# A change to a kernel

A Trainium2 kernel in raw Bass for eight cores. Each change is traced through the code before it is run; then its result is given, and at the end why.

## The inputs

From the reference program:

~~~python
kernel_name = 'mk_dlrm_tower_d1_rec_r8_d5b4e5'
~~~

The reference program's inputs, by name, type and shape, before any split over the cores:

~~~text
dense_ctx: float32 [2048, 16]
ids: int32 [2048, 32]
tbl_0: float32 [1000, 32]
tbl_1: float32 [1000, 32]
tbl_2: float32 [1000, 32]
tbl_3: float32 [125000, 32]
tbl_4: float32 [1000, 32]
tbl_5: float32 [125000, 32]
tbl_6: float32 [1000, 32]
tbl_7: float32 [12500, 32]
tbl_8: float32 [1000, 32]
tbl_9: float32 [125000, 32]
tbl_10: float32 [12500, 32]
tbl_11: float32 [12500, 32]
tbl_12: float32 [125000, 32]
tbl_13: float32 [1000, 32]
tbl_14: float32 [12500, 32]
tbl_15: float32 [125000, 32]
tbl_16: float32 [125000, 32]
tbl_17: float32 [12500, 32]
tbl_18: float32 [1250, 32]
tbl_19: float32 [125000, 32]
tbl_20: float32 [1250, 32]
tbl_21: float32 [12500, 32]
tbl_22: float32 [12500, 32]
tbl_23: float32 [1000, 32]
tbl_24: float32 [1250, 32]
tbl_25: float32 [1250, 32]
tbl_26: float32 [1000, 32]
tbl_27: float32 [1250, 32]
tbl_28: float32 [1000, 32]
tbl_29: float32 [1000, 32]
tbl_30: float32 [1250, 32]
tbl_31: float32 [1000, 32]
W_top1: float32 [145, 512]
b_top1: float32 [512]
W_top2: float32 [512, 256]
b_top2: float32 [256]
W_top3: float32 [256, 1]
L0_rec_W0: float32 [128, 1024]
L0_rec_b0: float32 [128]
L0_rec_W1: float32 [128, 2048]
L0_rec_b1: float32 [128]
L0_rec_W2: float32 [1, 2048]
L0_rec_b2: float32 [1]
~~~

## The kernel

This version passes the check below. Parts that the changes do not touch are left out, as marked.

~~~python
import numpy as np
import concourse.bass as bass
from concourse import mybir
from contextlib import ExitStack
F32 = mybir.dt.float32
F32R = mybir.dt.float32r
I32 = mybir.dt.int32
ALU = mybir.AluOpType
ACT = mybir.ActivationFunctionType
AX = mybir.AxisListType
CORES = 8
B, F, D = 2048 // CORES, 32, 32
O = 128
H = O // 2
DENSE, HID1, HID2 = 16, 512, 256
T = 512
SB = T // D
NQ = B // SB
QUAD = 4
NK = NQ // QUAD
REP = 128 // F
ROT_PAIRS = F // REP // 2
GATHERS = SB * F // 128
SHIFT_S, SHIFT_HALF = 4, F // 2
SHIFT0 = [t % 4 + SHIFT_HALF * (t // 4) for t in range(2 * ROT_PAIRS)]
ROT = 2 * ROT_PAIRS
W0_TILES, W1_TILES, W2_TILES = 4, 16, QUAD
W1_SPLIT = W1_TILES // 2 + 2
AHEAD = 2
PICKS = 2 + ROT // 2
LAYER1 = [("L1", u, half, 0) for u in range(ROT_PAIRS) for half in range(2)]
STREAM = LAYER1[0:4] + [("L0", 0, 0, 2)] + LAYER1[4:6] + [("L0", 1, 0, 2)] + LAYER1[6:8]
FIRST_STREAM = (LAYER1[0:4] + [("L0", 0, 0, 1), ("L0", 1, 0, 1)] + LAYER1[4:6] + [("L0", 0, 0, 2)] + LAYER1[6:8]
                + [("L0", 1, 0, 2)])
def forms_of(entry):
    kind, u, half, _ = entry
    return "split" if kind == "L1" and half == 1 and u >= 1 else "whole"
P_RING, PART_RING = 8, 4
X_RING, XG_RING, XQ_RING, XREP_RING, DIRECT_RING = 3, 4, 3, 2, 3
LOW_BACK = 2
AT_Z0, AT_Z1 = 3, 6
AT_H1LO, AT_DIRECT = 7, 7
AT_V = 7
AT_X_MAIN = {**{(q, 9): q + AHEAD for q in range(1, NQ - AHEAD)}, (0, 6): 1, (0, 11): 2}
AT_FIRST_Z0 = 7
Z2_PRODUCT, Z2_SUM, Z2_OUT = (1, 3), (1, 5), (1, 6)
WARM_UP = 10
TOP_LOAD_STEP = 2
XS_AT = {0: [3], 1: [6], 3: [8], 4: [9], 5: [10, 11], 6: [12], 7: [13], 8: [14], 9: [15]}
XS_LATE = {0: [4, 5], 1: [7]}
XQ_AT = {1: [0, 1, 2, 3, 4, 5], 2: [6, 7], 4: [8], 5: [9], 6: [10, 11], 7: [12], 8: [13], 9: [14], 10: [15]}
def gather_after(q, g):
    if q < QUAD:
        return None if q < 3 else 1 + g // 2
    n = (q - QUAD) * GATHERS + g
    return 2 + 7 * n // 8 if q < 2 * QUAD else 20 + 2 * (n - QUAD * GATHERS)
TO_HID1, TO_HID2, TO_Y = [(13, 9), (14, 1), (14, 2), (14, 3)], (15, 3), (15, 5)
HID1_OUT, HID2_OUT, Y_OUT = {(14, 3): (0, 1), (14, 7): (2, 3)}, (15, 6), (15, 7)
MLP_BLOCKS = [(0, 3 * QUAD * SB), (3 * QUAD * SB, B)]
LAST_B = MLP_BLOCKS[-1][1] - MLP_BLOCKS[-1][0]
class Slot:
    def __init__(self, entry, step, at):
        self.kind, self.u, self.half, ahead = entry
        self.split = forms_of(entry) == "split"
        self.step, self.at = step, at
        self.q = step + ahead
def all_slots():
    slots = [Slot(e, -1, u) for u, e in enumerate([("L0", 0, 0, 1), ("L0", 1, 0, 1)])]
    for q in range(NQ):
        stream = FIRST_STREAM if q == 0 else STREAM if q + AHEAD < NQ else LAYER1
        slots += [Slot(e, q, at) for at, e in enumerate(stream)]
    part = 0
    for n, x in enumerate(slots):
        x.n = n + 1
        part += x.split
        x.part = part
    return slots
SLOTS = all_slots()
STEPS = {q: [x for x in SLOTS if x.step == q] for q in range(-1, NQ)}
PARTS = [x for x in SLOTS if x.split]
FIRST_L1 = next(x.n for x in SLOTS if x.kind == "L1")
def slot_of(kind, q, u, half=0):
    return next(x for x in SLOTS if (x.kind, x.q, x.u, x.half) == (kind, q, u, half))
def last_of(kind, q):
    return [x for x in SLOTS if (x.kind, x.q) == (kind, q)][-1]
def windows(xs, q, first, rows):
    return bass.AP(tensor=xs.tensor, offset=xs.offset + (2 * F * q + first) * T,
                   ap=[[T, F], [SHIFT_S * T, REP], [1, rows * T]])
def scratch_rows(xs, q, n):
    return bass.AP(tensor=xs.tensor, offset=xs.offset + 2 * F * q * T + GATHERS * D * n,
                   ap=[[T, F], [F * T, 2], [1, GATHERS * D]])
def px_unit(q):
    return q if q < QUAD else QUAD - 1 + q // QUAD
def last_chunk(unit):
    return unit if unit < QUAD else QUAD * (unit - QUAD + 2) - 1
PX_AT = {(0, 5): 1, (0, 10): 2, (1, 6): 3, **{(QUAD * k - AHEAD, 8): QUAD - 1 + k for k in range(1, NK)}}
def build(nc, table, ids, dense_ctx, w0_d, w0x_d, w1_d, w2_d, bias_d, ones_d, pick_d,
          W_top1, b_top1, W_top2, b_top2, W_top3, out):
    ctx = ExitStack()
    with ctx:
        def sb(name, shape, dt=F32):
            return ctx.enter_context(nc.sbuf_tensor(name, shape, dt))
        def ps(name, shape):
            return ctx.enter_context(nc.psum_tensor(name, shape, F32))
        def sem(name):
            return ctx.enter_context(nc.semaphore(name))
        xs = nc.dram_tensor("x_scratch", (NQ, 2 * F, T), F32).ap()
        ids_t = sb("ids_t", [128, NQ * GATHERS + 1], I32)
        idx, base = ids_t[:, 0:NQ * GATHERS], ids_t[:, NQ * GATHERS:NQ * GATHERS + 1]
        XG = sb("XG", [128, XG_RING, GATHERS * D])
        XQ, XQrot = sb("XQ", [128, XQ_RING, T]), sb("XQrot", [128, T])
        xrep = sb("xrep", [128, XREP_RING, T])
        xrot = sb("xrot", [128, X_RING, ROT, T])
# ... lines 114 to 116 left out
        P = sb("P", [128, P_RING, 2, T])
        Phi, Plo = sb("Phi", [128, PART_RING, 2, T], F32R), sb("Plo", [128, PART_RING, 2, T], F32R)
        PX = sb("PX", [128, T])
# ... lines 120 to 123 left out
        Qp = sb("Qp", [128, T])
# ... lines 125 to 128 left out
        w0x_sum, w0x_low = sb("w0x_sum", [128, 4, 128]), sb("w0x_low", [128, 2, 128])
        W0xhi, W0xmix = sb("W0xhi", [128, 4, 128], F32R), sb("W0xmix", [128, 2, 128], F32R)
        W0f, W1f = sb("W0f", [128, W0_TILES, 128]), sb("W1f", [128, W1_TILES, 128])
        split_tiles = W1_TILES - W1_SPLIT
        W1hi, W1lo = sb("W1hi", [128, split_tiles, 128], F32R), sb("W1lo", [128, split_tiles, 128], F32R)
        W2hi, W2lo = sb("W2hi", [128, W2_TILES, 128], F32R), sb("W2lo", [128, W2_TILES, 128], F32R)
# ... lines 135 to 143 left out
        bt2_row, wt3_row = (w0x[0:n, r, 0:2, :].rearrange("p q n -> p (q n)") for r, n in ((0, 1), (1, LAST_B)))
        y, hid2_last = xrep[0:1, 0, 0:MLP_BLOCKS[0][1]], xrep[0:LAST_B, 1, 0:HID2]
        w0a, w0b = (hid1[:, 2 * n:2 * n + 2, :].rearrange("p k n -> p (k n)").rearrange("p (t n) -> p t n", n=128)
                    for n in range(2))
        w2 = hid2[:, :, :].rearrange("p k n -> p (k n)").rearrange("p (t n) -> p t n", n=128)
        pick = P[:, P_RING - 1, :, :].rearrange("p t n -> p (t n)").rearrange("p (k n) -> p k n", n=128)
        first_banks, last_banks = ps("first_banks", [128, 4, T]), ps("last_banks", [128, 4, T])
        pz1, pV = first_banks[:, 0:2, :], first_banks[:, 2:4, :]
        pz0, pM = last_banks[:, 0:2, :], last_banks[:, 2:4, :]
        def picked(k):
            banks, k = (first_banks, k) if k < QUAD else (last_banks, k - QUAD)
            return banks[:, :, GATHERS * D * k:GATHERS * D * k + GATHERS * D]
        def by_blocks(a):
            return a.rearrange("p (n c) -> p n c", n=REP)
        idx_loaded, idx_ready = sem("idx_loaded"), sem("idx_ready")
        w0_loaded, w0x_loaded, w2_loaded, bias_loaded = (sem("w0_loaded"), sem("w0x_loaded"), sem("w2_loaded"),
                                                         sem("bias_loaded"))
        top_loaded, w1f_loaded = sem("top_loaded"), sem("w1f_loaded")
        w2f_loaded, pick_loaded = sem("w2f_loaded"), sem("pick_loaded")
        pick_done, copied_a, copied_v, h_spread = (sem("pick_done"), sem("copied_a"), sem("copied_v"),
                                                   sem("h_spread"))
        w0_sum, w_hi, w_low_rows, w_lo, z2m_zero = (sem("w0_sum"), sem("w_hi"), sem("w_low_rows"), sem("w_lo"),
                                                    sem("z2m_zero"))
        xg_gathered = [sem(f"xg_gathered{r}") for r in range(XG_RING)]
        xs_written = [sem(f"xs_written{r}") for r in range(XG_RING)]
        xq_loaded = [sem(f"xq_loaded{r}") for r in range(XQ_RING)]
        xqrot_loaded = sem("xqrot_loaded")
        xrep_loaded = [sem(f"xrep_loaded{r}") for r in range(XREP_RING)]
        early_loaded = [sem(f"early_loaded{r}") for r in range(X_RING)]
        across_loaded = {q: sem(f"across_loaded{q}") for q in (1, 2)}
        late_loaded = [sem(f"late_loaded{r}") for r in range(X_RING)]
        h_made = sem("h_made")
        h_loaded = [sem(f"h_loaded{r}") for r in range(2)]
        made = sem("made")
        hi_ready, lo_ready, main_done = sem("hi_ready"), sem("lo_ready"), sem("main_done")
        px_made, pxhi_ready, pxlo_ready = sem("px_made"), sem("pxhi_ready"), sem("pxlo_ready")
# ... lines 180 to 187 left out
        TOP_LOADS = 10
        def gathered(q):
            return xg_gathered[q % XG_RING], 16 * GATHERS * (q // XG_RING + 1)
        def written(q):
            return xs_written[q % XG_RING], 16 * REP * (q // XG_RING + 1)
        def write_scratch(engine, q, parts):
            engine.wait_ge(*gathered(q))
            for n in parts:
                engine.dma_start(scratch_rows(xs, q, n), XG[F * n:F * n + F, q % XG_RING, :].unsqueeze(1)
                                 .broadcast_to([F, 2, GATHERS * D])).then_inc(xs_written[q % XG_RING], 16)
        def turn(q, ring):
            return 16 * (q // ring + 1)
        def turn_past_first(q, ring):
            return 16 * ((q + ring - 1) // ring)
        def hid1_psum(blk, m):
            first, end = MLP_BLOCKS[blk]
            n = end - first
            if blk == 0:
                return pM[:, m // 2, n * (m % 2):n * (m % 2) + n]
            return pM[:, m, 0:n] if m < 2 else pz0[:, m % 2, 0:n]
        block = ctx.enter_context(nc.Block())
        @block.sync
        def _(sp):
            def load_xrep(q):
                if q >= XREP_RING:
                    sp.wait_ge(made, last_of("L0", q - XREP_RING).n)
                    if q - XREP_RING < QUAD:
                        sp.wait_ge(px_made, q - XREP_RING + 1)
                sp.wait_ge(*written(q))
                sp.dma_start(xrep[:, q % XREP_RING, :], xs[q, 0:F, :].unsqueeze(1).broadcast_to([F, REP, T])
                             ).then_inc(xrep_loaded[q % XREP_RING], 16)
            def load_early(q):
                if q >= X_RING:
                    sp.wait_ge(made, slot_of("L1", q - X_RING, 1, 1).n)
                sp.wait_ge(*written(q))
                sp.dma_start(xrot[:, q % X_RING, 0:ROT // 2, :].rearrange("p r t -> p (r t)"),
                             windows(xs, q, SHIFT0[0], ROT // 2)).then_inc(early_loaded[q % X_RING], 16)
            def load_across(q):
                sp.wait_ge(*written(q))
                sp.dma_start(xrot[:, q % X_RING, ROT // 2, :], windows(xs, q, SHIFT0[ROT // 2], 1)).then_inc(across_loaded[q], 16)
            def load_late(q):
                if q >= X_RING:
                    sp.wait_ge(made, last_of("L1", q - X_RING).n)
                    if q - X_RING < QUAD:
                        sp.wait_ge(px_made, q - X_RING + 1)
                sp.wait_ge(*written(q))
                first = ROT // 2 + (q < X_RING)
                sp.dma_start(xrot[:, q % X_RING, first:ROT, :].rearrange("p r t -> p (r t)"),
                             windows(xs, q, SHIFT0[first], ROT - first)).then_inc(late_loaded[q % X_RING], 16)
            def load_xq(q):
                k, c = divmod(q, QUAD)
                rows = slice(F * c, F * c + F)
                if k >= XQ_RING:
                    sp.wait_ge(q_done, k - XQ_RING + 1)
                sp.wait_ge(*written(q))
                sp.dma_start(XQ[rows, k % XQ_RING, :], xs[q, 0:F, :]).then_inc(xq_loaded[k % XQ_RING], 16)
                if k >= 1:
                    if k >= 2:
                        sp.wait_ge(px_made, QUAD + k - 1)
                    sp.dma_start(XQrot[rows, :], xs[q, F // 2:F // 2 + F, :]).then_inc(xqrot_loaded, 16)
            def load_top(n):
                to, of = [(wt1[:, :], W_top1[0:128, :]),
                          (wtz[:, :], W_top1[128:129, :].broadcast_to([128, HID1])),
                          (wtd, W_top1[129:129 + DENSE, :]),
                          (denseT, dense_ctx),
                          (wt2[:, :, :], W_top2.rearrange("(k p) n -> p k n", p=128)),
                          (wt3[:, :, :], W_top3.rearrange("(k p) n -> p k n", p=128)),
                          (bt1[:, :], b_top1.rearrange("(m p) -> p m", p=128)),
                          (bt2[:, :], b_top2.rearrange("(m p) -> p m", p=128)),
                          (bt2_row, b_top2.rearrange("(o n) -> o n", o=1)),
                          (wt3_row, W_top3.rearrange("n o -> o n").broadcast_to([LAST_B, HID2]))][n]
                sp.dma_start(to, of, allow_slow_non_contiguous=True).then_inc(top_loaded, 16)
            sp.dma_start(ids_t[:, :], ids).then_inc(idx_loaded, 16)
            sp.dma_start(P[:, P_RING - 1, :, :].rearrange("p t n -> p (t n)"), pick_d).then_inc(pick_loaded, 16)
            write_scratch(sp, 0, range(REP))
            load_late(0)
            write_scratch(sp, 1, range(REP))
            load_xrep(1)
            load_early(1)
            load_across(1)
            write_scratch(sp, 2, range(REP))
            load_late(1)
            load_xrep(2)
            load_early(2)
            load_across(2)
            load_late(2)
            for q in range(NQ):
                for c in XS_AT.get(q, []):
                    write_scratch(sp, c, range(REP))
                for c in XQ_AT.get(q, []):
                    load_xq(c)
                if q + X_RING < NQ:
# ... lines 280 to 290 left out
            sp.dma_start(out[MLP_BLOCKS[1][0]:B, :], y_last[:, :]).then_inc(stored, 16)
            sp.wait_ge(stored, 16 * len(MLP_BLOCKS))
        @block.gpsimd
        def _(pool):
            def gather(q, g):
                if q == XG_RING and g == 0:
                    pool.wait_ge(pick_done, PICKS)
                if q >= XG_RING and g == 0:
                    pool.wait_ge(*written(q - XG_RING))
                after = gather_after(q, g)
                if after is not None:
                    pool.wait_ge(made, after)
                n = q * GATHERS + g
                nc.gpsimd.indirect_dma_start(XG[:, q % XG_RING, D * g:D * g + D], None, table,
                                             bass.IndirectOffsetOnAxis(ap=idx[:, n:n + 1], axis=0)
                                             ).then_inc(xg_gathered[q % XG_RING], 16)
            pool.wait_ge(idx_ready, 1)
            for q in range(NQ):
                for g in range(GATHERS):
                    gather(q, g)
        @block.vector
        def _(dve):
            def product(x):
                ring = x.n - 1
                if ring >= P_RING:
                    before = SLOTS[ring - P_RING]
                    if before.split:
                        dve.wait_ge(lo_ready, before.part)
                    else:
                        dve.wait_ge(main_done, before.n)
                pair = xrot[:, x.q % X_RING, 2 * x.u:2 * x.u + 2, :]
                if 2 * x.u >= ROT // 2:
                    dve.wait_ge(late_loaded[x.q % X_RING], turn(x.q, X_RING))
                    if x.q in across_loaded:
                        dve.wait_ge(across_loaded[x.q], 16)
                elif x.q == 0:
                    dve.wait_ge(copied_a, 3 + x.u)
                    dve.wait_ge(copied_v, 2)
                else:
                    dve.wait_ge(early_loaded[x.q % X_RING], turn_past_first(x.q, X_RING))
                if x.kind == "L1" and x.q == 0:
                    dve.wait_ge(h_spread, x.half + 1)
                    other = pV[:, x.half, :]
                elif x.kind == "L1":
                    dve.wait_ge(h_loaded[x.q % 2], 2 * turn_past_first(x.q, 2))
                    other = hrep[:, x.q % 2, x.half, :]
                else:
                    if x.q == 0:
                        dve.wait_ge(copied_a, 1)
                    else:
                        dve.wait_ge(xrep_loaded[x.q % XREP_RING], turn_past_first(x.q, XREP_RING))
                    other = xrep[:, x.q % XREP_RING, :]
                nc.vector.tensor_tensor(P[:, ring % P_RING, :, :], pair,
                                        other.unsqueeze(1).broadcast_to([128, 2, T]), ALU.mult).then_inc(made, 1)
            def low_part(x):
                if not x.split:
                    return
                dve.wait_ge(hi_ready, x.part)
                whole = P[:, (x.n - 1) % P_RING, :, :]
                r = (x.part - 1) % PART_RING
                nc.vector.tensor_tensor(Plo[:, r, :, :], whole, Phi[:, r, :, :].bitcast(F32),
                                        ALU.subtract).then_inc(lo_ready, 1)
            def px_product(unit):
                if unit >= 1:
                    dve.wait_ge(pxlo_ready, unit)
                if unit < QUAD:
                    if unit == 0:
                        dve.wait_ge(copied_a, 1)
                        dve.wait_ge(copied_v, 2)
                    else:
                        if unit in across_loaded:
                            dve.wait_ge(across_loaded[unit], 16)
                        else:
                            dve.wait_ge(late_loaded[unit % X_RING], turn(unit, X_RING))
                        dve.wait_ge(xrep_loaded[unit % XREP_RING], turn_past_first(unit, XREP_RING))
                    one = xrep[:, unit % XREP_RING, :]
                    other = xrot[:, unit % X_RING, ROT // 2, :]
                else:
                    k = unit - QUAD + 1
                    dve.wait_ge(xqrot_loaded, 16 * QUAD * k)
                    dve.wait_ge(xq_loaded[k % XQ_RING], QUAD * turn(k, XQ_RING))
                    one, other = XQ[:, k % XQ_RING, :], XQrot[:, :]
                nc.vector.tensor_tensor(PX[:, :], one, other, ALU.mult).then_inc(px_made, 1)
            def px_low(unit):
                dve.wait_ge(pxhi_ready, unit + 1)
                nc.vector.tensor_tensor(PXlo[:, unit % 2, :], PX[:, :], PXhi[:, unit % 2, :].bitcast(F32),
                                        ALU.subtract).then_inc(pxlo_ready, 1)
            def h1_low(q):
                dve.wait_ge(h1_ready, q + 1)
                nc.vector.tensor_tensor(h1[H:128, :], h1f, h1[0:H, :].bitcast(F32),
                                        ALU.subtract).then_inc(h1lo_ready, 1)
            def direct_sum(q):
                dve.wait_ge(z0_read, q + 1)
                dve.wait_ge(z1_read, q + 1)
                nc.vector.tensor_reduce(feat[:, SB * q:SB * q + SB],
                                        direct[:, q % DIRECT_RING, :].rearrange("p (b d) -> p b d", d=D),
                                        AX.X, ALU.add).then_inc(direct_used, 1)
            def z2_product(k):
                if k >= 1:
                    dve.wait_ge(z2_sum, k)
                dve.wait_ge(v_done, QUAD * (k + 1))
                dve.wait_ge(xq_loaded[k % XQ_RING], QUAD * turn(k, XQ_RING))
                nc.vector.tensor_tensor(Qp[:, :], pV[:, k % 2, :], XQ[:, k % XQ_RING, :], ALU.mult).then_inc(q_done, 1)
            dve.wait_ge(idx_loaded, 16)
            nc.vector.tensor_tensor(idx, idx, base.broadcast_to([128, NQ * GATHERS]), ALU.add).then_inc(idx_ready, 1)
            dve.wait_ge(w0_loaded, 16)
            nc.vector.tensor_tensor(W0f[:, :, :], w0a, w0b, ALU.add).then_inc(w0_sum, 1)
            dve.wait_ge(w0x_loaded, 16)
            nc.vector.tensor_tensor(w0x_sum[:, :, :], w0x[:, 0, :, :], w0x[:, 1, :, :], ALU.add).then_inc(w0_sum, 1)
            nc.vector.memset(ones_row[:, :], 1.0)
            nc.vector.memset(z2m[:, :, :, :, :], 0.0).then_inc(z2m_zero, 1)
            dve.wait_ge(w_hi, 1)
            nc.vector.tensor_tensor(w0x_low[:, :, :], w0x_sum[:, 0:2, :], W0xhi[:, 0:2, :].bitcast(F32),
                                    ALU.subtract).then_inc(w_low_rows, 1)
            dve.wait_ge(w_low_rows, 1)
            nc.vector.tensor_tensor(W0xmix[:, :, :], w0x_low[:, :, :], W0xhi[:, 2:4, :].bitcast(F32),
                                    ALU.add).then_inc(w_lo, 1)
            for k in range(QUAD, PICKS):
                dve.wait_ge(pick_done, PICKS)
                nc.vector.tensor_copy(by_blocks(xrot[:, 0, k - 1, :]), picked(k)).then_inc(copied_v, 1)
            for x in STEPS[-1]:
                product(x)
            px_product(0)
            px_low(0)
            dve.wait_ge(w_hi, 2)
            dve.wait_ge(w1f_loaded, 16)
            nc.vector.tensor_tensor(W1lo[:, :, :], W1f[:, W1_SPLIT:W1_TILES, :], W1hi[:, :, :].bitcast(F32),
                                    ALU.subtract).then_inc(w_lo, 1)
            dve.wait_ge(w_hi, 3)
            dve.wait_ge(w2_loaded, 16)
            nc.vector.tensor_tensor(W2lo[:, :, :], w2, W2hi[:, :, :].bitcast(F32), ALU.subtract).then_inc(w_lo, 1)
            order = [x for q in range(NQ) for x in STEPS[q]]
            behind = [None] * LOW_BACK + order
            for q in range(NQ):
                for x in STEPS[q]:
                    product(x)
                    back = behind[order.index(x)]
                    if back is not None:
                        low_part(back)
                    if (q, x.at) in PX_AT:
                        px_product(PX_AT[q, x.at])
                    if (q, x.at - 1) in PX_AT:
                        px_low(PX_AT[q, x.at - 1])
                    if q >= 1 and x.at == AT_H1LO:
                        h1_low(q - 1)
                    if q >= 1 and x.at == AT_DIRECT:
# ... lines 437 to 445 left out
            nc.vector.scalar_tensor_tensor(hid2_last, pz1[0:end - first, 0, 0:HID2], 0.0, wt3_row[:, :],
                                           ALU.max, ALU.mult).then_inc(y_terms, 1)
            dve.wait_ge(y_terms, 1)
            nc.vector.tensor_reduce(y_last[:, :], hid2_last, AX.X, ALU.add).then_inc(y_ready, 1)
        @block.scalar
        def _(act):
            def high_part(x):
                if not x.split:
                    return
                if x.part > PART_RING:
                    act.wait_ge(main_done, PARTS[x.part - 1 - PART_RING].n)
                act.wait_ge(made, x.n)
                whole = P[:, (x.n - 1) % P_RING, :, :]
                nc.scalar.copy(Phi[:, (x.part - 1) % PART_RING, :, :], whole).then_inc(hi_ready, 1)
            def px_high(unit):
                act.wait_ge(px_made, unit + 1)
                if unit >= 2:
                    act.wait_ge(z0_done, last_chunk(unit - 2) + 1)
                nc.scalar.copy(PXhi[:, unit % 2, :], PX[:, :]).then_inc(pxhi_ready, 1)
            def z0_out(q):
                act.wait_ge(z0_done, q + 1)
                if q == 1:
                    act.wait_ge(h_spread, 2)
                elif q >= 2:
                    act.wait_ge(h_loaded[(q - 1) % 2], 2 * turn_past_first(q - 1, 2))
                nc.scalar.activation(hT, pz0[0:H, q % 2, :], ACT.Relu,
                                     bias=b0t[0:H, :]).then_inc(h_made, 1)
                if q >= DIRECT_RING:
                    act.wait_ge(direct_used, q - DIRECT_RING + 1)
                nc.scalar.activation(direct[0:H, q % DIRECT_RING, :], pz0[H:128, q % 2, :], ACT.Relu,
                                     bias=b0t[H:128, :]).then_inc(z0_read, 1)
            def spread_h(q):
                act.wait_ge(h_made, q + 1)
                if q >= 2:
                    act.wait_ge(made, last_of("L1", q - 2).n)
                for half in range(2):
                    act.dma_start(hrep[:, q % 2, half, :], hT[F * half:F * half + F, :].unsqueeze(1)
                                  .broadcast_to([F, REP, T])).then_inc(h_loaded[q % 2], 16)
            def z1_out(q):
                act.wait_ge(main_done, last_of("L1", q).n)
                z = pz1[:, q % 2, :]
                if q >= 1:
                    act.wait_ge(v_done, q)
                if q + 1 < NQ:
                    nc.scalar.activation(h1[0:H, :], z[0:H, :], ACT.Relu, bias=b1t[0:H, :])
                nc.scalar.activation(h1f, z[0:H, :], ACT.Relu, bias=b1t[0:H, :]).then_inc(h1_ready, 1)
                nc.scalar.activation(direct[H:128, q % DIRECT_RING, :], z[H:128, :], ACT.Relu,
                                     bias=b1t[H:128, :]).then_inc(z1_read, 1)
            def z2_out(k):
                act.wait_ge(z2_sum, k + 1)
                if k == 0:
                    act.wait_ge(z2m_zero, 1)
                for b in range(REP):
                    rows = slice(D * b, D * b + D)
                    sums = pV[rows, k % 2, 0:SB // REP * QUAD].rearrange("p (n c) -> p c n", c=QUAD)
                    nc.scalar.activation(z2m[rows, k, :, :, b], sums, ACT.Relu, bias=b2t[rows, :]).then_inc(z2_ready, 1)
            act.dma_start(hid1[:, :, :].rearrange("p k n -> p (k n)"), w0_d).then_inc(w0_loaded, 16)
            act.dma_start(w0x[:, :, :, :].rearrange("p k t n -> p (k t n)"), w0x_d).then_inc(w0x_loaded, 16)
            act.dma_start(bias[:, :], bias_d).then_inc(bias_loaded, 16)
            act.dma_start(W1f[:, :, :], w1_d).then_inc(w1f_loaded, 16)
            act.dma_start(w2, w2_d).then_inc(w2_loaded, 16)
            act.dma_start(W2f[:, :], w2_d[0:H, W2_TILES - 1, :]).then_inc(w2f_loaded, 16)
            act.dma_start(ones[:, :], ones_d).then_inc(ones_loaded, 16)
            act.wait_ge(w0_sum, 2)
            nc.scalar.copy(W0xhi[:, :, :], w0x_sum[:, :, :]).then_inc(w_hi, 1)
            for k in range(QUAD):
                act.wait_ge(pick_done, QUAD)
                to = xrep[:, 0, :] if k == 0 else xrot[:, 0, k - 1, :]
                nc.scalar.copy(by_blocks(to), picked(k)).then_inc(copied_a, 1)
            act.wait_ge(w1f_loaded, 16)
            nc.scalar.copy(W1hi[:, :, :], W1f[:, W1_SPLIT:W1_TILES, :]).then_inc(w_hi, 1)
            px_high(0)
            act.wait_ge(bias_loaded, 16)
            z0_out(0)
            act.wait_ge(w2_loaded, 16)
            nc.scalar.copy(W2hi[:, :, :], w2).then_inc(w_hi, 1)
            def hid1_out(blk, parts=range(HID1 // 128)):
                first, end = MLP_BLOCKS[blk]
                for m in parts:
                    act.wait_ge(hid1_done, 4 * blk + (2 * (m // 2) + 2 if blk == 0 else m + 1))
                    nc.scalar.activation(hid1[:, m, first:end], hid1_psum(blk, m), ACT.Relu,
                                         bias=bt1[:, m:m + 1]).then_inc(hid1_act, 1)
            def hid2_out():
                first, end = MLP_BLOCKS[0]
                for m in range(HID2 // 128):
                    act.wait_ge(hid2_done, m + 1)
                    nc.scalar.activation(hid2[:, m, first:end], pM[:, m, 0:end - first], ACT.Relu,
                                         bias=bt2[:, m:m + 1]).then_inc(hid2_act, 1)
            def y_out():
                act.wait_ge(y_done, 1)
                nc.scalar.copy(y, pM[0:1, 0, 0:MLP_BLOCKS[0][1]]).then_inc(y_copied, 1)
            for q in range(NQ):
                for x in STEPS[q]:
                    high_part(x)
                    if (q, x.at) in PX_AT:
                        px_high(PX_AT[q, x.at])
                    if q < NQ - 1 and x.at == (AT_Z0 if q else AT_FIRST_Z0):
                        z0_out(q + 1)
                        spread_h(q + 1)
                    if q >= 1 and x.at == AT_Z1:
                        z1_out(q - 1)
# ... lines 547 to 559 left out
        def _(pe):
            def main(x):
                if x.kind == "L0":
                    acc, full_w = pz0[:, x.q % 2, :], W0f[:, 2 * x.u:2 * x.u + 2, :]
                    opens, closes = x.u == 0, False
                    if opens and x.q >= 2:
                        pe.wait_ge(z0_read, x.q - 1)
                else:
                    first = W1_TILES // 2 * x.half + 2 * x.u
                    acc, full_w = pz1[:, x.q % 2, :], W1f[:, first:first + 2, :]
                    split = slice(first - W1_SPLIT, first - W1_SPLIT + 2)
                    opens, closes = (x.u, x.half) == (0, 0), x is last_of("L1", x.q)
                    if opens and x.q >= 2:
                        pe.wait_ge(z1_read, x.q - 1)
                    if x.n == FIRST_L1:
                        pe.wait_ge(w1f_loaded, 16)
                if x.split:
                    r = (x.part - 1) % PART_RING
                    if x.part == 1:
                        pe.wait_ge(w_lo, 2)
                    hi_w, lo_w = W1hi[:, split, :], W1lo[:, split, :]
                    pe.wait_ge(hi_ready, x.part)
                    for t in range(2):
                        nc.tensor.matmul(acc, lo_w[:, t, :], Phi[:, r, t, :], start=opens and t == 0, stop=False)
                        nc.tensor.matmul(acc, hi_w[:, t, :], Phi[:, r, t, :], start=False, stop=False)
                    pe.wait_ge(lo_ready, x.part)
                    for t in range(2):
                        last = nc.tensor.matmul(acc, hi_w[:, t, :], Plo[:, r, t, :], start=False,
                                                stop=closes and t == 1)
                else:
                    pe.wait_ge(made, x.n)
                    for t in range(2):
                        last = nc.tensor.matmul(acc, full_w[:, t, :], P[:, (x.n - 1) % P_RING, t, :],
                                                start=opens and t == 0, stop=closes and t == 1)
                last.then_inc(main_done, 1)
            def x_main(q):
                pe.wait_ge(pxlo_ready, px_unit(q) + 1)
                acc, r = pz0[:, q % 2, :], px_unit(q) % 2
                rows, n = (slice(0, 128), 0) if q < QUAD else (slice(F * (q % QUAD), F * (q % QUAD) + F), 1)
                nc.tensor.matmul(acc, W0xmix[rows, n, :], PXhi[rows, r, :], start=False, stop=False)
                nc.tensor.matmul(acc, W0xhi[rows, n, :], PXlo[rows, r, :], start=False, stop=True).then_inc(z0_done, 1)
# ... lines 601 to 613 left out
            def layer2_sum(k):
                if k == 0:
                    pe.wait_ge(ones_loaded, 16)
                pe.wait_ge(q_done, k + 1)
                for n in range(SB // REP):
                    last = nc.tensor.matmul(pV[:, k % 2, QUAD * n:QUAD * n + QUAD], Qp[:, 128 * n:128 * n + 128],
                                            ones[:, :], start=True, stop=True)
                last.then_inc(z2_sum, 1)
            def to_hid1(blk, part=0):
# ... lines 623 to 625 left out
                def dense(m):
                    nc.tensor.matmul(hid1_psum(blk, m), wtd[:, 128 * m:128 * m + 128], denseT[:, first:end],
                                     start=True, stop=False)
                def features(m):
                    nc.tensor.matmul(hid1_psum(blk, m), wt1[:, 128 * m:128 * m + 128], feat[:, first:end],
                                     start=False, stop=False)
                def layer2_sums(m):
                    nc.tensor.matmul(hid1_psum(blk, m), wtz[:, 128 * m:128 * m + 128], z2,
                                     start=False, stop=True).then_inc(hid1_done, 1)
                pe.wait_ge(top_loaded, 16 * TOP_LOADS)
                if blk == 0:
                    pe.wait_ge(direct_used, end // SB)
                    pe.wait_ge(z2_ready, REP * quads.stop)
                    dense(part)
                    features(part)
                    layer2_sums(part)
                else:
# ... lines 643 to 654 left out
                    features(3)
                    pe.wait_ge(z2_ready, REP * quads.stop)
                    for m in range(HID1 // 128):
                        layer2_sums(m)
            def to_hid2():
                first, end = MLP_BLOCKS[0]
                for k in range(HID1 // 128):
                    pe.wait_ge(hid1_act, 4)
                    for m in range(HID2 // 128):
                        last = nc.tensor.matmul(pM[:, m, 0:end - first], wt2[:, k, 128 * m:128 * m + 128],
                                                hid1[:, k, first:end], start=k == 0, stop=k == 3)
                        if k == 3:
                            last.then_inc(hid2_done, 1)
            def to_y():
                first, end = MLP_BLOCKS[0]
                pe.wait_ge(hid2_act, 2)
                for k in range(HID2 // 128):
                    last = nc.tensor.matmul(pM[0:1, 0, 0:end - first], wt3[:, k, :], hid2[:, k, first:end],
                                            start=k == 0, stop=k == 1)
                last.then_inc(y_done, 1)
            def last_to_hid2():
                first, end = MLP_BLOCKS[1]
                sums = pz1[0:end - first, 0, 0:HID2]
                for k in range(HID1 // 128):
                    pe.wait_ge(hid1_act, 4 + k + 1)
                    last = nc.tensor.matmul(sums, hid1[:, k, first:end], wt2[:, k, :], start=False, stop=k == 3)
                last.then_inc(hid2_done, 1)
            pe.wait_ge(w0_sum, 1)
            for n in range(WARM_UP):
                nc.tensor.matmul(pz0[:, 1, :], W0f[:, 0, :], W0f[:, :, :].rearrange("p t n -> p (t n)"),
                                 start=True, stop=True)
            pe.wait_ge(pick_loaded, 16)
            pe.wait_ge(*gathered(0))
            for k in range(PICKS):
                for n in range(REP):
                    rows = slice(F * n, F * n + F)
                    last = nc.tensor.matmul(picked(k)[:, n, :], pick[rows, k, :], XG[rows, 0, :], start=True, stop=True)
                last.then_inc(pick_done, 1)
            pe.wait_ge(copied_v, 2)
            for x in STEPS[-1]:
                main(x)
            pe.wait_ge(w_lo, 1)
            x_main(0)
            pe.wait_ge(h_made, 1)
            for half in range(2):
                nc.tensor.matmul(pV[:, half, :], pick[0:H, PICKS + half, :], hT, start=True, stop=True).then_inc(h_spread, 1)
            for q in range(NQ):
                for x in STEPS[q]:
                    main(x)
                    if (q, x.at) in AT_X_MAIN:
                        x_main(AT_X_MAIN[q, x.at])
                    if q >= 1 and x.at == AT_V:
                        if q == 1:
                            pe.wait_ge(w_lo, 3)
                        layer2(q - 1)
                    if q >= QUAD and (q % QUAD, x.at) == Z2_SUM:
# ... lines 711 to 719 left out
def rotations():
    i, s = np.divmod(np.arange(128), REP)
    return (i[:, None] + np.array(SHIFT0)[None, :] + SHIFT_S * s[:, None]) % F
def laid_out(inputs):
# ... lines 724 to 731 left out
    pair = W0[:, f, across].T
    w0x = np.zeros((2, 4, 128, O), W0.dtype)
    for term, rows in enumerate((pair[:F // 2], pair[F // 2:])):
        for half in range(2):
            w0x[term, 2 * half, 128 // 2 * half:128 // 2 * (half + 1):REP] = rows
            for c in range(QUAD):
                w0x[term, 2 * half + 1, F * c + F // 2 * half:F * c + F // 2 * (half + 1)] = rows
    w1 = np.concatenate([W1[:, i + F * half, m].transpose(1, 2, 0) for half in range(2)], axis=1)
    pick = np.zeros((128, PICKS + 2, 128), np.float32)
    for k in range(PICKS):
        of = np.arange(128) // REP if k == 0 else m[:, k - 1]
        for n in range(REP):
            pick[F * n + of, k, np.arange(128)] = 1
    for half in range(2):
        pick[F * half + np.arange(128) // REP, PICKS + half, np.arange(128)] = 1
    w2 = np.zeros((128, W2_TILES, 128), W2.dtype)
    for c in range(QUAD):
# ... lines 749 to 760 left out
    base = np.broadcast_to(np.tile(first_row, REP).astype(ids.dtype)[:, None], (CORES, 128, 1))
# ... lines 762 to 765 left out
def kernel(**inputs):
# ... lines 767 to 770 left out
    d = {name: nc.dram_tensor("in_" + name, a.shape, mybir.dt.from_np(a.dtype), kind="ExternalInput").ap()
         for name, a in {**shared, **own[0]}.items()}
    out = nc.dram_tensor("y_out", (B, 1), F32, kind="ExternalOutput").ap()
# ... lines 774 to 779 left out
~~~

## The check

Each version is built for the chip and then run in the instruction-level simulator with its race detector on. The run must end, and the outputs must be finite and agree with the reference within bounds. A version can fail by a data race, a semaphore race, a deadlock, NaN or inf, wrong values, a read of memory that it has not written, or a refusal by the build. The simulator fills memory that was never written with NaN and refuses most reads of bytes that still belong to an earlier tile. The race detector takes semaphore waits and drains, with what follows from them, as order. Queue order serves between TensorE's matmuls and transposes, except in the row-tile case below; on another engine it does not order a compute instruction's write after an earlier compute instruction's read, whatever the distance. It also counts as data races, when nothing orders them, two engines on one PSUM bank and 32-partition quadrant, reads included; two matmuls from different row tiles of one tiling mode into one bank and quadrant; and two Pool instructions in which different Q7 cores both read or both write the same 16 partitions, the cores being counted from each operand's start partition. A wait on an engine's compute instruction covers its earlier compute instructions. Most reads of SBUF or PSUM bytes last written under another tensor's name are refused, padding included.

## Change 1, to the kernel above

~~~diff
--- before.py
+++ after.py
@@ -27,7 +27,9 @@
 W0_TILES, W1_TILES, W2_TILES = 4, 16, QUAD
 W1_SPLIT = W1_TILES // 2 + 2
 AHEAD = 2
-PICKS = 2 + ROT // 2
+PICKED = [None, 0, 1, ROT // 2, 2, 3]
+PICKS = len(PICKED)
+W = GATHERS * D
 LAYER1 = [("L1", u, half, 0) for u in range(ROT_PAIRS) for half in range(2)]
 STREAM = LAYER1[0:4] + [("L0", 0, 0, 2)] + LAYER1[4:6] + [("L0", 1, 0, 2)] + LAYER1[6:8]
 FIRST_STREAM = (LAYER1[0:4] + [("L0", 0, 0, 1), ("L0", 1, 0, 1)] + LAYER1[4:6] + [("L0", 0, 0, 2)] + LAYER1[6:8]
@@ -44,7 +46,8 @@
 AT_X_MAIN = {**{(q, 9): q + AHEAD for q in range(1, NQ - AHEAD)}, (0, 6): 1, (0, 11): 2}
 AT_FIRST_Z0 = 7
 Z2_PRODUCT, Z2_SUM, Z2_OUT = (1, 3), (1, 5), (1, 6)
-WARM_UP = 10
+WARM_UP, WARM_KEEP = 7, 1
+W1_PARTS, W2_PARTS = (0, 1), (0, 7)
 TOP_LOAD_STEP = 2
 XS_AT = {0: [3], 1: [6], 3: [8], 4: [9], 5: [10, 11], 6: [12], 7: [13], 8: [14], 9: [15]}
 XS_LATE = {0: [4, 5], 1: [7]}
@@ -147,21 +150,27 @@
                     for n in range(2))
         w2 = hid2[:, :, :].rearrange("p k n -> p (k n)").rearrange("p (t n) -> p t n", n=128)
         pick = P[:, P_RING - 1, :, :].rearrange("p t n -> p (t n)").rearrange("p (k n) -> p k n", n=128)
-        first_banks, last_banks = ps("first_banks", [128, 4, T]), ps("last_banks", [128, 4, T])
-        pz1, pV = first_banks[:, 0:2, :], first_banks[:, 2:4, :]
-        pz0, pM = last_banks[:, 0:2, :], last_banks[:, 2:4, :]
-        def picked(k):
-            banks, k = (first_banks, k) if k < QUAD else (last_banks, k - QUAD)
-            return banks[:, :, GATHERS * D * k:GATHERS * D * k + GATHERS * D]
+        pz0, picked_banks = ps("pz0", [128, 2, T]), ps("picked_banks", [128, 6, T])
+        pz1, pV, pM = (picked_banks[:, 2 * n:2 * n + 2, :] for n in range(3))
         def by_blocks(a):
             return a.rearrange("p (n c) -> p n c", n=REP)
+        def piece(k, n):
+            if k < QUAD:
+                return picked_banks[:, n, W * k:W * k + W]
+            return picked_banks[:, QUAD + n // 2, 2 * W * (n % 2) + W * (k - QUAD):2 * W * (n % 2) + W * (k - QUAD) + W]
+        second_banks = picked_banks[:, QUAD:6, :].rearrange("p b (n t c) -> p (b n) t c", n=2, c=W)
+        def picked(k):
+            return picked_banks[:, 0:REP, W * k:W * k + W] if k < QUAD else second_banks[:, :, k - QUAD, :]
+        picked_pair = picked_banks[:, 0:REP, W:3 * W].rearrange("p n (t c) -> p t n c", c=W)
+        def copy_of(k):
+            return by_blocks(xrep[:, 0, :] if k == 0 else xrot[:, 0, PICKED[k], :])
         idx_loaded, idx_ready = sem("idx_loaded"), sem("idx_ready")
         w0_loaded, w0x_loaded, w2_loaded, bias_loaded = (sem("w0_loaded"), sem("w0x_loaded"), sem("w2_loaded"),
                                                          sem("bias_loaded"))
         top_loaded, w1f_loaded = sem("top_loaded"), sem("w1f_loaded")
         w2f_loaded, pick_loaded = sem("w2f_loaded"), sem("pick_loaded")
-        pick_done, copied_a, copied_v, h_spread = (sem("pick_done"), sem("copied_a"), sem("copied_v"),
-                                                   sem("h_spread"))
+        pick_done, pick_first, copied = sem("pick_done"), sem("pick_first"), sem("copied")
+        h_spread, warm_zero = sem("h_spread"), sem("warm_zero")
         w0_sum, w_hi, w_low_rows, w_lo, z2m_zero = (sem("w0_sum"), sem("w_hi"), sem("w_low_rows"), sem("w_lo"),
                                                     sem("z2m_zero"))
         xg_gathered = [sem(f"xg_gathered{r}") for r in range(XG_RING)]
@@ -258,18 +267,20 @@
                           (wt3_row, W_top3.rearrange("n o -> o n").broadcast_to([LAST_B, HID2]))][n]
                 sp.dma_start(to, of, allow_slow_non_contiguous=True).then_inc(top_loaded, 16)
             sp.dma_start(ids_t[:, :], ids).then_inc(idx_loaded, 16)
+            sp.wait_ge(idx_loaded, 16)
             sp.dma_start(P[:, P_RING - 1, :, :].rearrange("p t n -> p (t n)"), pick_d).then_inc(pick_loaded, 16)
             write_scratch(sp, 0, range(REP))
+            sp.dma_start(W1f[:, :, :], w1_d).then_inc(w1f_loaded, 16)
+            write_scratch(sp, 1, range(REP))
             load_late(0)
-            write_scratch(sp, 1, range(REP))
             load_xrep(1)
             load_early(1)
             load_across(1)
             write_scratch(sp, 2, range(REP))
-            load_late(1)
             load_xrep(2)
             load_early(2)
             load_across(2)
+            load_late(1)
             load_late(2)
             for q in range(NQ):
                 for c in XS_AT.get(q, []):
@@ -294,7 +305,7 @@
         def _(pool):
             def gather(q, g):
                 if q == XG_RING and g == 0:
-                    pool.wait_ge(pick_done, PICKS)
+                    pool.wait_ge(pick_done, 3)
                 if q >= XG_RING and g == 0:
                     pool.wait_ge(*written(q - XG_RING))
                 after = gather_after(q, g)
@@ -323,10 +334,9 @@
                     dve.wait_ge(late_loaded[x.q % X_RING], turn(x.q, X_RING))
                     if x.q in across_loaded:
                         dve.wait_ge(across_loaded[x.q], 16)
-                elif x.q == 0:
-                    dve.wait_ge(copied_a, 3 + x.u)
-                    dve.wait_ge(copied_v, 2)
-                else:
+                if x.q == 0:
+                    dve.wait_ge(copied, PICKS if x.kind == "L1" else (1, 3)[x.u])
+                elif 2 * x.u < ROT // 2:
                     dve.wait_ge(early_loaded[x.q % X_RING], turn_past_first(x.q, X_RING))
                 if x.kind == "L1" and x.q == 0:
                     dve.wait_ge(h_spread, x.half + 1)
@@ -335,11 +345,16 @@
                     dve.wait_ge(h_loaded[x.q % 2], 2 * turn_past_first(x.q, 2))
                     other = hrep[:, x.q % 2, x.half, :]
                 else:
+                    other = xrep[:, x.q % XREP_RING, :]
                     if x.q == 0:
-                        dve.wait_ge(copied_a, 1)
+                        if x.u == 0:
+                            pair = picked_pair
+                            other = by_blocks(other).unsqueeze(1).broadcast_to([128, 2, REP, W])
+                            nc.vector.tensor_tensor(P[:, ring % P_RING, :, :].rearrange("p t (n c) -> p t n c", n=REP),
+                                                    pair, other, ALU.mult).then_inc(made, 1)
+                            return
                     else:
                         dve.wait_ge(xrep_loaded[x.q % XREP_RING], turn_past_first(x.q, XREP_RING))
-                    other = xrep[:, x.q % XREP_RING, :]
                 nc.vector.tensor_tensor(P[:, ring % P_RING, :, :], pair,
                                         other.unsqueeze(1).broadcast_to([128, 2, T]), ALU.mult).then_inc(made, 1)
             def low_part(x):
@@ -355,14 +370,15 @@
                     dve.wait_ge(pxlo_ready, unit)
                 if unit < QUAD:
                     if unit == 0:
-                        dve.wait_ge(copied_a, 1)
-                        dve.wait_ge(copied_v, 2)
+                        dve.wait_ge(copied, 1)
+                        nc.vector.tensor_tensor(by_blocks(PX[:, :]), by_blocks(xrep[:, 0, :]), picked(QUAD - 1),
+                                                ALU.mult).then_inc(px_made, 1)
+                        return
+                    if unit in across_loaded:
+                        dve.wait_ge(across_loaded[unit], 16)
                     else:
-                        if unit in across_loaded:
-                            dve.wait_ge(across_loaded[unit], 16)
-                        else:
-                            dve.wait_ge(late_loaded[unit % X_RING], turn(unit, X_RING))
-                        dve.wait_ge(xrep_loaded[unit % XREP_RING], turn_past_first(unit, XREP_RING))
+                        dve.wait_ge(late_loaded[unit % X_RING], turn(unit, X_RING))
+                    dve.wait_ge(xrep_loaded[unit % XREP_RING], turn_past_first(unit, XREP_RING))
                     one = xrep[:, unit % XREP_RING, :]
                     other = xrot[:, unit % X_RING, ROT // 2, :]
                 else:
@@ -391,6 +407,7 @@
                 dve.wait_ge(v_done, QUAD * (k + 1))
                 dve.wait_ge(xq_loaded[k % XQ_RING], QUAD * turn(k, XQ_RING))
                 nc.vector.tensor_tensor(Qp[:, :], pV[:, k % 2, :], XQ[:, k % XQ_RING, :], ALU.mult).then_inc(q_done, 1)
+            nc.vector.memset(Qp[:, :], 0.0).then_inc(warm_zero, 1)
             dve.wait_ge(idx_loaded, 16)
             nc.vector.tensor_tensor(idx, idx, base.broadcast_to([128, NQ * GATHERS]), ALU.add).then_inc(idx_ready, 1)
             dve.wait_ge(w0_loaded, 16)
@@ -405,20 +422,19 @@
             dve.wait_ge(w_low_rows, 1)
             nc.vector.tensor_tensor(W0xmix[:, :, :], w0x_low[:, :, :], W0xhi[:, 2:4, :].bitcast(F32),
                                     ALU.add).then_inc(w_lo, 1)
-            for k in range(QUAD, PICKS):
-                dve.wait_ge(pick_done, PICKS)
-                nc.vector.tensor_copy(by_blocks(xrot[:, 0, k - 1, :]), picked(k)).then_inc(copied_v, 1)
-            for x in STEPS[-1]:
-                product(x)
+            product(STEPS[-1][0])
             px_product(0)
+            product(STEPS[-1][1])
             px_low(0)
-            dve.wait_ge(w_hi, 2)
-            dve.wait_ge(w1f_loaded, 16)
-            nc.vector.tensor_tensor(W1lo[:, :, :], W1f[:, W1_SPLIT:W1_TILES, :], W1hi[:, :, :].bitcast(F32),
-                                    ALU.subtract).then_inc(w_lo, 1)
-            dve.wait_ge(w_hi, 3)
-            dve.wait_ge(w2_loaded, 16)
-            nc.vector.tensor_tensor(W2lo[:, :, :], w2, W2hi[:, :, :].bitcast(F32), ALU.subtract).then_inc(w_lo, 1)
+            def w1_low():
+                dve.wait_ge(w_hi, 2)
+                dve.wait_ge(w1f_loaded, 16)
+                nc.vector.tensor_tensor(W1lo[:, :, :], W1f[:, W1_SPLIT:W1_TILES, :], W1hi[:, :, :].bitcast(F32),
+                                        ALU.subtract).then_inc(w_lo, 1)
+            def w2_low():
+                dve.wait_ge(w_hi, 3)
+                dve.wait_ge(w2_loaded, 16)
+                nc.vector.tensor_tensor(W2lo[:, :, :], w2, W2hi[:, :, :].bitcast(F32), ALU.subtract).then_inc(w_lo, 1)
             order = [x for q in range(NQ) for x in STEPS[q]]
             behind = [None] * LOW_BACK + order
             for q in range(NQ):
@@ -427,6 +443,10 @@
                     back = behind[order.index(x)]
                     if back is not None:
                         low_part(back)
+                    if (q, x.at) == W1_PARTS:
+                        w1_low()
+                    if (q, x.at) == W2_PARTS:
+                        w2_low()
                     if (q, x.at) in PX_AT:
                         px_product(PX_AT[q, x.at])
                     if (q, x.at - 1) in PX_AT:
@@ -499,26 +519,30 @@
                     rows = slice(D * b, D * b + D)
                     sums = pV[rows, k % 2, 0:SB // REP * QUAD].rearrange("p (n c) -> p c n", c=QUAD)
                     nc.scalar.activation(z2m[rows, k, :, :, b], sums, ACT.Relu, bias=b2t[rows, :]).then_inc(z2_ready, 1)
+            act.wait_ge(idx_loaded, 16)
             act.dma_start(hid1[:, :, :].rearrange("p k n -> p (k n)"), w0_d).then_inc(w0_loaded, 16)
             act.dma_start(w0x[:, :, :, :].rearrange("p k t n -> p (k t n)"), w0x_d).then_inc(w0x_loaded, 16)
             act.dma_start(bias[:, :], bias_d).then_inc(bias_loaded, 16)
-            act.dma_start(W1f[:, :, :], w1_d).then_inc(w1f_loaded, 16)
+            act.wait_ge(w0_sum, 2)
+            nc.scalar.copy(W0xhi[:, :, :], w0x_sum[:, :, :]).then_inc(w_hi, 1)
+            act.wait_ge(pick_done, 1)
+            nc.scalar.copy(copy_of(0), picked(0)).then_inc(copied, 1)
+            act.wait_ge(pick_done, 3)
+            for k in (4, 5):
+                nc.scalar.copy(copy_of(k), picked(k)).then_inc(copied, 1)
+            px_high(0)
+            for k in (1, 2, 3):
+                nc.scalar.copy(copy_of(k), picked(k)).then_inc(copied, 1)
+            act.wait_ge(bias_loaded, 16)
+            z0_out(0)
+            act.wait_ge(w1f_loaded, 16)
+            nc.scalar.copy(W1hi[:, :, :], W1f[:, W1_SPLIT:W1_TILES, :]).then_inc(w_hi, 1)
             act.dma_start(w2, w2_d).then_inc(w2_loaded, 16)
             act.dma_start(W2f[:, :], w2_d[0:H, W2_TILES - 1, :]).then_inc(w2f_loaded, 16)
             act.dma_start(ones[:, :], ones_d).then_inc(ones_loaded, 16)
-            act.wait_ge(w0_sum, 2)
-            nc.scalar.copy(W0xhi[:, :, :], w0x_sum[:, :, :]).then_inc(w_hi, 1)
-            for k in range(QUAD):
-                act.wait_ge(pick_done, QUAD)
-                to = xrep[:, 0, :] if k == 0 else xrot[:, 0, k - 1, :]
-                nc.scalar.copy(by_blocks(to), picked(k)).then_inc(copied_a, 1)
-            act.wait_ge(w1f_loaded, 16)
-            nc.scalar.copy(W1hi[:, :, :], W1f[:, W1_SPLIT:W1_TILES, :]).then_inc(w_hi, 1)
-            px_high(0)
-            act.wait_ge(bias_loaded, 16)
-            z0_out(0)
-            act.wait_ge(w2_loaded, 16)
-            nc.scalar.copy(W2hi[:, :, :], w2).then_inc(w_hi, 1)
+            def w2_high():
+                act.wait_ge(w2_loaded, 16)
+                nc.scalar.copy(W2hi[:, :, :], w2).then_inc(w_hi, 1)
             def hid1_out(blk, parts=range(HID1 // 128)):
                 first, end = MLP_BLOCKS[blk]
                 for m in parts:
@@ -537,6 +561,8 @@
             for q in range(NQ):
                 for x in STEPS[q]:
                     high_part(x)
+                    if (q, x.at) == W2_PARTS:
+                        w2_high()
                     if (q, x.at) in PX_AT:
                         px_high(PX_AT[q, x.at])
                     if q < NQ - 1 and x.at == (AT_Z0 if q else AT_FIRST_Z0):
@@ -679,22 +705,33 @@
                     pe.wait_ge(hid1_act, 4 + k + 1)
                     last = nc.tensor.matmul(sums, hid1[:, k, first:end], wt2[:, k, :], start=False, stop=k == 3)
                 last.then_inc(hid2_done, 1)
-            pe.wait_ge(w0_sum, 1)
-            for n in range(WARM_UP):
-                nc.tensor.matmul(pz0[:, 1, :], W0f[:, 0, :], W0f[:, :, :].rearrange("p t n -> p (t n)"),
-                                 start=True, stop=True)
+            def keep_warm(count):
+                for n in range(count):
+                    nc.tensor.matmul(pz0[:, 1, :], Qp[:, 0:128], Qp[:, :], start=True, stop=True)
+            pe.wait_ge(warm_zero, 1)
+            keep_warm(WARM_UP)
             pe.wait_ge(pick_loaded, 16)
             pe.wait_ge(*gathered(0))
-            for k in range(PICKS):
+            def pick_one(k, n):
+                rows = slice(F * n, F * n + F)
+                return nc.tensor.matmul(piece(k, n), pick[rows, k, :], XG[rows, 0, :], start=True, stop=True)
+            for k in range(QUAD):
                 for n in range(REP):
-                    rows = slice(F * n, F * n + F)
-                    last = nc.tensor.matmul(picked(k)[:, n, :], pick[rows, k, :], XG[rows, 0, :], start=True, stop=True)
-                last.then_inc(pick_done, 1)
-            pe.wait_ge(copied_v, 2)
+                    last = pick_one(k, n)
+            last.then_inc(pick_done, 1)
+            for first in range(2):
+                if first == 1:
+                    pe.wait_ge(pick_first, 2)
+                for n in (first, first + 2):
+                    pick_one(QUAD, n)
+                    pick_one(QUAD + 1, n).then_inc(pick_done if first else pick_first, 1)
+            pe.wait_ge(w0_sum, 1)
             for x in STEPS[-1]:
                 main(x)
             pe.wait_ge(w_lo, 1)
             x_main(0)
+            keep_warm(WARM_KEEP)
+            pe.wait_ge(copied, PICKS)
             pe.wait_ge(h_made, 1)
             for half in range(2):
                 nc.tensor.matmul(pV[:, half, :], pick[0:H, PICKS + half, :], hT, start=True, stop=True).then_inc(h_spread, 1)
@@ -739,7 +776,7 @@
     w1 = np.concatenate([W1[:, i + F * half, m].transpose(1, 2, 0) for half in range(2)], axis=1)
     pick = np.zeros((128, PICKS + 2, 128), np.float32)
     for k in range(PICKS):
-        of = np.arange(128) // REP if k == 0 else m[:, k - 1]
+        of = np.arange(128) // REP if k == 0 else m[:, PICKED[k]]
         for n in range(REP):
             pick[F * n + of, k, np.arange(128)] = 1
     for half in range(2):
~~~

### Trace

1. Hunks in order.
 - `PICKED` has 6 entries, so `PICKS` is 6; `W` = 4·32 = 128.
 - `WARM_UP` becomes 7, with new `WARM_KEEP` = 1, `W1_PARTS` and `W2_PARTS`.
 - PSUM becomes `pz0` (2 banks) plus `picked_banks` (6), holding `pz1`, `pV` and `pM`; new views `piece`, `second_banks`, `picked_pair`.
 - Semaphores `pick_first`, `copied`, `warm_zero` replace `copied_a` and `copied_v`.
 - SP waits for ids, takes over the W1f load and moves `load_late(0)` and `load_late(1)`.
 - Pool waits for `pick_done` 3.
 - DVE: product 1 and `px_product(0)` read PSUM, `Qp` is zeroed, and W1/W2 low parts move into step 0.
 - ACT: copies are reordered, W2hi moves to (0,7), and w2 loads are later.
 - PE: warm-up from `Qp`, picks reordered, a late warm matmul, a wait on `copied`.
 - `laid_out`: `m[:, PICKED[k]]`.

2. Constants. REP = 4, ROT_PAIRS = 4, ROT = 8, so the old PICKS was 2+4 = 6, as now. Old pick k fed xrot index k-1 from column k-1 of `m`. New picks 1..5 feed indices 0, 1, 4, 2, 3 from the same columns, through `copy_of` and `m[:, PICKED[k]]`. All of 0..4 are filled; `load_late(0)` has `first = ROT // 2 + 1` = 5 and fills 5..7. Nothing in slot 0 is missing or doubly written.

3. PSUM space and views. 2+6 = 8 banks, exactly the eight. `piece(k,n)` for k<4 is bank n, columns 128k. For k = 4, 5 it is bank 4+n//2, columns 256(n%2)+128(k-4). `second_banks` splits 512 into n=2, t=2, c=128; the merge (b n) has steps 512 and 256, which is uniform. Index 3, t=1 is bank 5, columns 384..511; `piece(5,3)` gives the same. `picked_pair` at t=0,1 gives columns 128.. and 256.., picks 1 and 2, which are xrot 0 and 1: the pair of u=0.

4. Do different row tiles meet in one bank? Each pick has K=32 at partitions 32n, so row tile n. For k<4 tile n owns bank n. For k=4,5, `first` = 0 issues n=0 (bank 4) and n=2 (bank 5), with `pick_first` reaching 2. Then `pe.wait_ge(pick_first, 2)` precedes n=1 (bank 4) and n=3 (bank 5). The increments sit on `pick_one(QUAD + 1, n)`, the later of each tile's two writes, so the wait covers all four. The shared banks are ordered by completion, not merely by queue. Each pick is `start=True` with no accumulation; the Trainium skill's PSUM page says `first_mm` clears bits and not data, so neighbouring columns survive.

5. `pick_done` counts: 1 after all of k<4, then 2 and 3 on `pick_one(5,1)` and `pick_one(5,3)`. ACT waits for 1 and 3, Pool for 3. Only PE increments it. Pool's 3 covers PE's last read of XG slot 0.

6. Can ACT and DVE meet in banks 0..3? ACT: copy 0 (banks 0..3) gives `copied` 1; copies 4, 5 read banks 4 and 5, giving 2 and 3; `px_high(0)` waits `px_made` 1; then copies 1, 2, 3 read banks 0..3. DVE: product 1 waits `copied` 1 and reads banks 0..3; `px_product(0)` reads `picked(3)`, same banks, and increments `px_made`. So DVE's two reads lie after ACT's copy 0 and, by `act.wait_ge(px_made, unit + 1)`, before copies 1..3. While DVE reads 0..3, ACT is in 4..5 and PE too is confined to 4..5 or `pz0`. The product of slot 2 reads only SBUF xrot 2, 3 after `copied` 3, which are exactly copies 4 and 5.

7. Operand legality. Product 1 has one PSUM input (`picked_pair`) and one SBUF input, so the one-PSUM-input limit holds; likewise PX. Free dims are [2,4,128] on all three operands, within three. Partition starts are all 0. The early `return` follows the `then_inc(made, 1)`, so slot 1 still counts; the `else` pairs with `if x.q == 0`, so q=0, u=1 falls through with `other` set.

8. Does PE overwrite picks too early? First writes to `picked_banks` after the picks are the `pV` spread (banks 2, 3) and then `pz1`. Both follow `pe.wait_ge(copied, PICKS)`, value 6, which by step 6 also implies DVE's reads. `STEPS[-1]` and `x_main(0)` write `pz0` bank 0 only.

9. Warm matmuls. `Qp` is zeroed by DVE's first instruction, and PE waits `warm_zero` 1 first. Outputs go to `pz0[:, 1, :]`; ACT's `z0_out(0)` reads bank 0, a different bank. Chunk 1 opens bank 1 later on PE with `start=True`. The first rewrite of `Qp`, `z2_product(0)`, waits `v_done` 4, which PE raises after the warm matmuls. No NaN and no lost sum.

10. Deadlock at the start? PE: picks, then main 1 and 2 (`made`), `w_lo` 1, `x_main(0)` (`pxlo_ready` 1), `copied` 6, `h_made` 1. DVE: sums, product 1 (`copied` 1), PX, product 2 (`copied` 3), `px_low(0)` (`pxhi_ready` 1). ACT: W0xhi (`w0_sum` 2), copies 0, 4, 5, `px_high(0)`, copies 1..3, `z0_out(0)` (`z0_done` 1). DVE's product 2 needs copies 4 and 5, which ACT issues before `px_high(0)`. `w0_sum` needs ACT loads gated only on ids. Every wait points backwards. DVE's first step-0 product needs `copied` 6 and `h_spread` 1, both reachable.

11. Moved splits. ACT makes W1hi (`w_hi` 2) after `z0_out(0)`; DVE `w1_low` at (0,1) waits for it and gives `w_lo` 2, before the first split slot at (0,3), where PE waits `w_lo` 2. At (0,7), DVE's product of slot 10 precedes `w2_low`, and ACT's `high_part` of slot 10 needs only that product before `w2_high`; w2's DMA is already issued on ACT. `w_hi` 3 leads to `w_lo` 3, needed first at q=1. Slot 10's product waits `main_done` 2, already met by the prologue. `px_high(1)` at (0,5) needs `px_product(1)`, issued by DVE at (0,5). No circle.

12. SP order. `load_late(1)` now comes behind `load_xrep(2)`, which waits `made` 2 and `px_made` 1. Both come from the DVE prologue, which needs no late load. W1f waits behind `gathered(0)`, needed by ACT only after its copies. Gathers of chunk 3 wait for `made` 1 and 2, also prologue. `load_xrep(2)` overwrites xrep slot 0 after both readers: product 2 and PX of chunk 0.

13. P slot 7 holds `pick`, still read by the spread. Its rewrite is slot 8's product; DVE's earlier slots 3..6 wait `h_spread` up to 2, so the reads are done. `load_early(3)` and `load_late(3)` wait on layer-1 products of chunk 0, which follow `copied` 6, so ACT's writes there are ordered.

14. Left out are `layer2` and parts of `to_hid1`, `kernel` and `laid_out`; nothing printed depends on a removed name there.

15. Weighing: no fault was found. The riskiest new access is DVE reading `picked_pair` and `picked(3)` from banks that ACT also copies; `px_high(0)`'s wait on `px_made`, between copies 5 and 1, closes it. The paired-bank row tiles are closed by `pick_first`. The forecast is that the version will pass.

Verdict before the run: it passes the check (chance of passing: 86 in 100).

### Result

The version passed the check. It also gave the right result on a Trainium2 chip.

## Why change 1 passed

A near version failed with a data race:

~~~text
PsumBankConflict: PSUM bank conflict (core 0): PE WRITE(picked_banks) and the earlier PE WRITE(picked_banks) both use PSUM bank 4, partitions 0-31, and nothing orders them: the earlier instruction is PE instruction #18 and engine PE is only synchronized with PE instructions through #0. PSUM collision: two Tensor Engine matmuls from different row tiles (stationary operands at SBUF partitions 64 and 0, tiling mode 32x128) write the same PSUM bank quadrant (partitions 0-127 and 0-127) without ordering. The PE array runs different row tiles of one tiling mode concurrently; on trn2 this is NRT error 1004 (PSUM_COLLISION) at 4 or more fp32 columns per matmul and silently wrong sums at 1-2 columns. [cut]
~~~

From that version to this one (the hunks that bear on the fault; 9 others are left out):

~~~diff
--- before.py
+++ after.py
@@ -151,27 +153,16 @@
         pz0, picked_banks = ps("pz0", [128, 2, T]), ps("picked_banks", [128, 6, T])
         pz1, pV, pM = (picked_banks[:, 2 * n:2 * n + 2, :] for n in range(3))
-        def picked(k):
-            n, c = GATHERS * D, by_pieces(picked_banks)
-            if k in (0, PICKS - 1):
-                c = (k > 0)
-                first = picked_banks[:, 0:1, (2 + c) * n:(3 + c) * n]
-                return bass.AP(tensor=first.tensor, offset=first.offset,
-                               ap=[list(first.ap[0]), [4 * T - 2 * n, 2], [T, 2], [1, n]])
-            return c[:, 2 * ((k - 1) // 2):2 * ((k - 1) // 2) + 4, 2 * ((k - 1) // 2) + (k - 1) % 2, :]
-        def picked_pair(u):
-            return by_pieces(picked_banks)[:, 2 * u:2 * u + 4, 2 * u:2 * u + 2, :].rearrange("p n t c -> p t n c")
-        def by_pieces(a):
-            return a.rearrange("p n (t c) -> p n t c", c=GATHERS * D)
         def by_blocks(a):
             return a.rearrange("p (n c) -> p n c", n=REP)
-        def by_halves(a):
-            return a.rearrange("p (m n c) -> p m n c", m=2, n=REP // 2)
         def piece(k, n):
-            if k in (0, PICKS - 1):
-                return picked(k)[:, n // 2, n % 2, :]
-            return picked(k)[:, n, :]
+            if k < QUAD:
+                return picked_banks[:, n, W * k:W * k + W]
+            return picked_banks[:, QUAD + n // 2, 2 * W * (n % 2) + W * (k - QUAD):2 * W * (n % 2) + W * (k - QUAD) + W]
+        second_banks = picked_banks[:, QUAD:6, :].rearrange("p b (n t c) -> p (b n) t c", n=2, c=W)
+        def picked(k):
+            return picked_banks[:, 0:REP, W * k:W * k + W] if k < QUAD else second_banks[:, :, k - QUAD, :]
+        picked_pair = picked_banks[:, 0:REP, W:3 * W].rearrange("p n (t c) -> p t n c", c=W)
         def copy_of(k):
-            to = xrep[:, 0, :] if k == 0 else xrot[:, 0, k - 1, :]
-            return by_halves(to) if k in (0, PICKS - 1) else by_blocks(to)
+            return by_blocks(xrep[:, 0, :] if k == 0 else xrot[:, 0, PICKED[k], :])
         idx_loaded, idx_ready = sem("idx_loaded"), sem("idx_ready")
         w0_loaded, w0x_loaded, w2_loaded, bias_loaded = (sem("w0_loaded"), sem("w0x_loaded"), sem("w2_loaded"),
@@ -720,9 +713,17 @@
             pe.wait_ge(pick_loaded, 16)
             pe.wait_ge(*gathered(0))
-            for k in range(PICKS):
+            def pick_one(k, n):
+                rows = slice(F * n, F * n + F)
+                return nc.tensor.matmul(piece(k, n), pick[rows, k, :], XG[rows, 0, :], start=True, stop=True)
+            for k in range(QUAD):
                 for n in range(REP):
-                    rows = slice(F * n, F * n + F)
-                    last = nc.tensor.matmul(piece(k, n), pick[rows, k, :], XG[rows, 0, :], start=True, stop=True)
-                last.then_inc(pick_done, 1)
+                    last = pick_one(k, n)
+            last.then_inc(pick_done, 1)
+            for first in range(2):
+                if first == 1:
+                    pe.wait_ge(pick_first, 2)
+                for n in (first, first + 2):
+                    pick_one(QUAD, n)
+                    pick_one(QUAD + 1, n).then_inc(pick_done if first else pick_first, 1)
             pe.wait_ge(w0_sum, 1)
             for x in STEPS[-1]:
~~~

The riskiest place is the set of one-hot pick matmuls. Each has K=32 and takes its row tile from `rows = slice(F * n, F * n + F)`. The rule comes from the message and from the Trainium skill's PSUM page: different row tiles of one tiling mode may not write one bank and quadrant at the same time, and queue order between two such TensorE writes is not enough.

For `k < QUAD`, `piece` keeps tile n in bank n of `picked_banks`. Picks 4 and 5 do share banks, tiles 0 and 1 in index 4 and tiles 2 and 3 in index 5. The loop issues n = 0, 2 first; `pe.wait_ge(pick_first, 2)` holds n = 1, 3 until both earlier tiles have completed.

The near version placed picks 1 and 2 in indices 0 to 3 and picks 3 and 4 in indices 2 to 5. Index 2 therefore took tile 2 (partition 64) and later tile 0, with no wait in `for k in range(PICKS):`. The message's start partitions 64 and 0 fit only that sharing. Its bank 4 is likely index 2 behind the two banks of `pz0`, and the pair is likely pick 2, n=2 against pick 3, n=0; the message does not name the picks. The skill page reports the collision as measured on trn2: error 1004 at 4 or more columns, and each pick writes 128.

The trace in hindsight. Step 4 decided it: it asked about row tiles sharing a bank and closed on `pick_first`, the very fault of the near version. Step 6 closed the ACT and DVE sharing of indices 0 to 3. Its words "reads only SBUF xrot 2, 3" leave out `xrep` slot 0, which the product of slot 2 reads too; that is also SBUF, and the wait for `copied` 3 covers copy 0.

Step 12 is false in "both readers: product 2 and PX of chunk 0": product 1 reads `xrep` slot 0 as well, so there are three; the wait for `made` 2 covers it.

The result settles the start-up order of steps 10 to 12 for the check, and the chip run also gave the right result. Step 14 left `layer2` and parts of `to_hid1`, `kernel` and `laid_out` unread. Its list is incomplete: some declarations and the ends of the SP, DVE, ACT and PE loops are not printed either.

To carry over. When a change repacks K=32 matmuls into shared PSUM banks, tabulate bank against row tile over all of them, and require a completion wait or an explicit drain wherever, within one tiling mode, a bank's quadrant changes tile.
